# A change to a kernel

A Trainium2 kernel in raw Bass. Each change is traced through the code before it is run; then its result is given, and at the end why.

## The inputs

The reference program's inputs, by name, type and shape:

~~~text
x: float32 [64, 128, 512]
ctx_2048: float32 [64, 128, 512]
mask_BxS2_bk0: bool [64, 128]
L0_ffn_G: float32 [512, 8]
L0_ffn_gate_w: float32 [8, 64, 512]
L0_ffn_up_w: float32 [8, 64, 512]
L0_ffn_down_w: float32 [8, 512, 64]
L0_ffn_lora_A: float32 [8, 16, 512]
L0_ffn_lora_B: float32 [8, 512, 16]
~~~

## The kernel

This version passes the check below. Parts that the changes do not touch are left out, as marked.

~~~python
from contextlib import ExitStack
import numpy as np
import concourse.bass as bass
from concourse import mybir
F32 = mybir.dt.float32
F32R = mybir.dt.float32r
BF16 = mybir.dt.bfloat16
I32 = mybir.dt.int32
U32 = mybir.dt.uint32
U8 = mybir.dt.uint8
ALU = mybir.AluOpType
ACT = mybir.ActivationFunctionType
AX = mybir.AxisListType
B, S, D = 64, 128, 512
P = 128
KD = D // P
E, FE, R = 8, 64, 16
TOK = B * S
EPS = 1e-5
BIG = 1e30
SCALE = 1.0 / np.sqrt(float(D))
TB = 4
NB = B // TB
EP = E - 1
REGION = TOK + 2 * P
PADS = [REGION * e + P for e in range(EP)]
FIRST = [at + P for at in PADS]
NOWHERE = EP * REGION
ROWS = NOWHERE + P
XW, SHIFT, RSTD, W1, ROW1, W2, ROW2, TOKEN = 520, 512, 513, 514, 515, 516, 517, 518
ZW = D + XW
NQ = TOK // P + EP - 1
GU = 2 * FE + R
WE = KD * GU
Q = FE // 2
KG = 3 * Q
assert 2 * R == Q
BA = 11
KA = TB * BA - (EP - 1)
COVER = TB * BA + 2 * EP
KEPT = 64
assert COVER <= NQ
GP = 32
# ... lines 44 to 49 left out
RX, RC, RE = 11, 6, 16
assert RC % 2 == 0
CG, CT = D, D + E
# ... lines 53 to 55 left out
IDENT, BEFORE, BASE, ROW0, LAST0, IOTA, NEXT, PART, SIGN, LOW, IDS, STRIPS = np.cumsum(
    [0, P, P, 2 * E, 2 * E, 2 * E, E, SEG, 1, 1, 1, TB]).tolist()
NCONST = STRIPS + 2 * E
def xattn_moe(nc, x, cc, mask, wg, dn, g, consts, out):
    with ExitStack() as stack:
        def sb_of(held, name, shape, dt=F32):
            return held.enter_context(nc.sbuf_tensor(name, [P] + shape, dt))
        def sb(name, shape, dt=F32):
            return sb_of(stack, name, shape, dt)
        def sem(name):
            return stack.enter_context(nc.semaphore(name))
        def bank(name):
            return stack.enter_context(nc.psum_tensor(name, [P, 512], F32))
        bank0, bank1, bank2, bank3 = (bank(f"bank{i}") for i in range(4))
# ... lines 70 to 76 stand in the diff
        dn_a, dn_b = sb("dn_a", [E, WE], F32R), sb("dn_b", [E, WE], F32R)
        wg_flat, a_flat, b_flat = (w[:].rearrange("p e f -> p (e f)") for w in (wg_sb, dn_a, dn_b))
        g_sb, g_mean, avg = sb("g_sb", [KD, E]), sb("g_mean", [E]), sb("avg", [P])
# ... lines 80 to 86 stand in the diff
        t1 = sb("t1", [2, KG])
        z_own = sb("z_own", [RO, ZW])
        hT = sb("hT", [2, KD, P])
        th, gg = sb("th", [2, FE]), sb("gg", [2, KG])
        ggT_a, ggT_b = sb("ggT_a", [2, P], F32R), sb("ggT_b", [2, P], F32R)
        Z = 16
        counts, filled, n_blocks = sb("counts", [2, E], I32), sb("filled", [2, E], I32), sb("n_blocks", [2, E], I32)
        left_i, total127, filled128 = sb("left_i", [2, E], I32), sb("total127", [2, E]), sb("filled128", [2, E])
        n_left, scan = sb("n_left", [2, E]), [sb(f"scan{i}", [2, Z + SEG]) for i in range(2)]
        starts, past, picked = sb("starts", [2, SEG + 1]), sb("past", [2, SEG]), sb("picked", [2, SEG])
        row_at, jump, jumps = sb("row_at", [2, SEG + 1]), sb("jump", [2, SEG]), sb("jumps", [2])
        bounds, over = sb("bounds", [2, SEG + 1]), sb("over", [2])
        lanes, skip = sb("lanes", [2, COVER - KA], BF16), sb("skip", [2, COVER - KA], I32)
        expert, table, table_i = sb("expert", [2]), sb("table", [4]), sb("table_i", [4, NQ], I32)
        with ExitStack() as sweep:
            dn_hi = sb_of(sweep, "dn_hi", [2, D])
            x_sb = sb_of(sweep, "x_sb", [RX, D])
            cc_sb = sb_of(sweep, "cc_sb", [RC, CW])
# ... lines 105 to 111 stand in the diff
            prob, rowsum, rinv = sb_of(sweep, "prob", [2, S]), sb_of(sweep, "rowsum", [2, 1]), sb_of(sweep, "rinv", [2, 1])
            pT = sb_of(sweep, "pT", [2, S])
# ... lines 114 to 123 stand in the diff
            slot = q % RI
            return z_own[:, slot, :] if slot < RO else z_shared[:, slot - RO, :]
        x1_rows = nc.dram_tensor("x1_rows", (ROWS, XW), F32).ap()
        z_rows = nc.dram_tensor("z_rows", (ROWS, ZW), F32).ap()
        x_loaded = [sem(f"x_loaded{i}") for i in range(RX)]
        cc_loaded = [sem(f"cc_loaded{i}") for i in range(RC)]
        const_loaded, g_loaded, wg_loaded, dn_loaded, dn_hi_ready, dn_low_left, dn_ready = map(
# ... lines 131 to 150 stand in the diff
        lanes_done, skip_ready = sem("lanes_done"), sem("skip_ready")
        padded = [sem(f"padded{k}") for k in range(2)]
        row_loaded = [sem(f"row_loaded{i}") for i in range(RI)]
        row_left = [sem(f"row_left{i}") for i in range(RI)]
        h_ready, hT_done, hT_ready, gu_done, th_ready, t1_ready, gg_ready, ggT_done, hi_ready, lo_ready, again, y_done, z_ready = map(
            sem, ("h_ready", "hT_done", "hT_ready", "gu_done", "th_ready", "t1_ready", "gg_ready", "ggT_done", "hi_ready", "lo_ready",
                  "again", "y_done", "z_ready"))
        def dn_part(i):
            return (dn_a, dn_b)[i % 2][:, i // 2, 0:D]
        def left(q, ring):
            return 16 * (q // ring)
# ... lines 162 to 171 stand in the diff
            return 0 <= t - stage < B
        def in_tick(t, stage):
# ... lines 174 to 176 left out
        def _(sp):
# ... lines 178 to 181 left out
            def load_cc(n):
                if n >= RC:
                    sp.wait_ge(readout_done, n - RC + 1)
                sp.dma_start(cc_sb[:, n % RC, :], cc[n]).then_inc(cc_loaded[n % RC], 16)
# ... lines 186 to 191 left out
            load_cc(1)
            load_x(5)
            load_cc(2)
            load_x(6)
            load_cc(3)
            load_x(7)
            load_x(8)
# ... lines 199 to 217 stand in the diff
                first = sp.value_load(table_i[KEPT:KEPT + 1, 2 + k, at:at + 1], min_val=0, max_val=ROWS - P)
                if q >= RI:
# ... lines 220 to 224 left out
            def scattered(batches):
                for i in range(RE // TB):
                    sp.wait_ge(x1_scattered[i], all_left(batches, i, RE // TB) * TB)
# ... lines 228 to 230 left out
            sp.wait_ge(tabT_ready, 1)
# ... lines 232 to 250 left out
        def _(pe):
            def turn_x(n):
# ... lines 253 to 255 left out
                for k in range(KD):
                    mm = pe.transpose(xT_ps[:, k * P:(k + 1) * P], xn[:, n % 2, k * P:(k + 1) * P], ident)
                mm.then_inc(xT_done, 1)
            def by_feature(n, k, width):
                at = CT + k * (S + E)
                return cc_sb[:, n % RC, at:at + width]
            def scores(n):
# ... lines 263 to 271 left out
                for k in range(KD):
                    mm = pe.matmul(sc_ps[:, 0:S + E], xnT[:, n % 2, k, :], by_feature(n, k, S + E), start=False, stop=(k == KD - 1))
                mm.then_inc(scores_done, 1)
            def strips_by_g(i):
# ... lines 276 to 281 left out
                for k in range(0, KD, 2):
                    for j in range(4):
                        mm = pe.matmul(rd_ps[0][j * GP:(j + 1) * GP, 0:S], g_strip[:, k + j % 2, :], by_feature(2 * i + j // 2, k + j % 2, S),
# ... lines 285 to 289 left out
            def mean_g():
                pe.wait_ge(avg_set, 1)
                pe.wait_ge(g_loaded, 16)
                for k in range(KD):
                    mm = pe.matmul(pT_ps[:, GMEAN:GMEAN + E], avg[:], g_sb[:, k, :], start=(k == 0), stop=(k == KD - 1))
                mm.then_inc(mean_done, 1)
            def turn_prob(n):
# ... lines 297 to 299 left out
                pe.transpose(pT_ps[:, 0:S], prob[:, n % 2, :], ident).then_inc(pT_done, 1)
            def readout(n):
                pe.wait_ge(pT_ready, n + 1)
                pe.wait_ge(prod_ready, n // 2 + 1)
                if n >= 2:
                    pe.wait_ge(logit_ready, n - 1)
# ... lines 306 to 334 stand in the diff
                    at = TABLES + k * (hi - lo)
                    mm = pe.matmul(rt_ps[:, at:at + hi - lo], table[:, k:k + 1].broadcast_to([P, P]), ident[:, lo:hi], start=True, stop=True)
                mm.then_inc(tabT_done, 1)
            def warm_up(n):
                for _ in range(n):
                    pe.matmul(rd_ps[1][:, 512:512 + P], ones[:], ones[:], start=True, stop=True)
            pe.wait_ge(ones_set, 1)
# ... lines 342 to 344 left out
            pe.matmul(rt_ps[:, 0:B], any_sb[0:B, :].broadcast_to([B, P]), ident[0:B, 0:B], start=True, stop=True).then_inc(valid_done, 1)
            warm_up(WARM[1])
            for t in range(SWEEP):
                if in_sweep(t, 1):
# ... lines 349 to 368 left out
            def turn_h(q):
# ... lines 370 to 375 left out
                for k in range(KD):
                    mm = pe.transpose(hT_ps[q % 2][:, k * P:(k + 1) * P], rows_of(q)[:, k * P:(k + 1) * P], ident)
                mm.then_inc(hT_done, 1)
            def expert_at(q):
                k, at = divmod(q, NQ)
# ... lines 381 to 385 left out
            def gate_up(q, at):
# ... lines 387 to 389 left out
                for k in range(KD):
                    mm = pe.matmul(gu_ps[q % 2][:, 0:GU], hT[:, q % 2, k, :], wg_flat[:, bass.ds(at + k * GU, GU)], start=(k == 0), stop=(k == KD - 1))
# ... lines 392 to 408 left out
            for t in range(TICKS):
                turn, into, gated, back = (in_tick(t, i) for i in range(4))
# ... lines 411 to 424 left out
                if back is not None:
                    down(back, experts.pop(back))
                if t == RANKED:
                    rank(NB - 1)
                if t == SHARED:
                    total(NB)
                if t == TABLE:
                    turn_table(1, KA, NQ)
                if t == SKIP:
                    pe.wait_ge(tab_step, 49)
                    pe.wait_ge(tabT_ready, 2)
                    pe.matmul(rt_ps[:, OVER:OVER + 2 * (COVER - KA)], ones[:], lanes[:].rearrange("p k q -> p (k q)"), start=True, stop=True).then_inc(lanes_done, 1)
        @block.scalar
        def _(act):
            def keep_xT(n):
                act.wait_ge(xT_done, n + 1)
                if n >= 2:
# ... lines 442 to 448 left out
            def keep_part(n):
# ... lines 450 to 453 left out
                act.activation(xg[:, n % 2, :], sc_ps[:, S:S + E], ACT.Copy, scale=std1[:, m % 2, b:b + 1]).then_inc(part_ready, 1)
# ... lines 455 to 459 left out
            def keep_prod(i):
                slot = 2 * i % RC
                act.wait_ge(prod_done, i + 1)
# ... lines 463 to 469 stand in the diff
                               bias=norm[:, m % 2, 0, b, 0:1]).then_inc(xn_ready, 1)
            def down_hi(i):
                act.wait_ge(dn_loaded, 16 * (i + 1))
                if i >= 2:
                    act.wait_ge(dn_ready, i - 1)
                act.activation(dn_hi[:, i % 2, :].bitcast(F32R), dn_part(i).bitcast(F32), ACT.Copy, scale=const_sb[:, SIGN:SIGN + 1]).then_inc(dn_hi_ready, 1)
            def down_left(i):
                act.wait_ge(dn_hi_ready, i + 1)
                act.activation(dn_part(i).bitcast(F32), dn_part(i).bitcast(F32), ACT.Copy, scale=const_sb[:, LOW:LOW + 1]).then_inc(dn_low_left, 1)
# ... lines 479 to 498 left out
            act.copy(valid[:], rt_ps[:, 0:B]).then_inc(valid_ready, 1)
            act.wait_ge(valid_ready, 1)
            for t in range(SWEEP):
# ... lines 502 to 505 left out
                if in_sweep(t, 0):
                    keep_xT(t)
                if in_sweep(t, 1):
                    keep_part(t - 1)
                    softmax_exp(t - 1)
                if in_sweep(t, -1):
                    normalise_x(t + 1)
                if in_sweep(t, 1) and t % 2 == 1:
# ... lines 514 to 523 stand in the diff
                act.activation(row[:, 0:D], row[:, D:2 * D], ACT.Identity, scale=row[:, D + RSTD:D + RSTD + 1],
                               bias=row[:, D + SHIFT:D + SHIFT + 1]).then_inc(h_ready, 1)
# ... lines 526 to 542 left out
            for t in range(TICKS):
# ... lines 544 to 552 left out
                if t == SHARED - 1:
                    router_exp(NB - 1)
        @block.vector
        def _(dve):
            def stats_x(n):
                dve.wait_ge(x_loaded[n % RX], 16 * (n // RX + 1))
                if n >= 2:
                    dve.wait_ge(mv1_ready, n - 1)
# ... lines 561 to 570 stand in the diff
                dve.memset(bias[:], 0.0).then_inc(bias_ready, 1)
                dve.wait_ge(any_ready, 1)
                dve.wait_ge(bias_ready, 1)
                dve.tensor_scalar(bias[0:B, 0:S], mask_sb[0:B, :], any_sb[0:B, :], BIG, ALU.subtract, ALU.mult).then_inc(bias_ready, 1)
            def mask_scores(n):
# ... lines 576 to 578 left out
                dve.tensor_tensor_reduce(masked[:, n % 2, :], sc_ps[:, 0:S], zeros[:], -SCALE, 3e38, ALU.add, ALU.min,
# ... lines 580 to 585 left out
            def add_readout(n):
# ... lines 587 to 592 left out
                dve.scalar_tensor_tensor(out=xe[:, n % RE, 0:D], in0=rd_ps[n % 2][:, RD:RG], scalar=rinv[:, n % 2, :], in1=x_sb[:, n % RX, :],
                                         op0=ALU.mult, op1=ALU.add).then_inc(x1_ready, 1)
            def stats_x1(n):
                dve.wait_ge(x1_ready, n + 1)
                if n >= 2:
                    dve.wait_ge(mv2_ready, n - 1)
                dve.bn_stats(st2[:, n % 2, :], xe[:, n % RE, 0:D]).then_inc(st2_done, 1)
# ... lines 600 to 607 stand in the diff
                m, b = divmod(n, TB)
                dve.wait_ge(part_ready, n + 1)
# ... lines 610 to 613 left out
                dve.scalar_tensor_tensor(out=lg[:, m % 2, b, :], in0=rd_ps[n % 2][:, RG:RG + E], scalar=rinv[:, n % 2, :], in1=xg[:, n % 2, :],
                                         op0=ALU.mult, op1=ALU.add).then_inc(logit_ready, 1)
            def slots_of(m):
                at = TB * m % RE
                return slice(at, at + TB)
            def best(n):
                m, b = divmod(n, TB)
                dve.wait_ge(logit_ready, n + 1)
                if m >= 2 and b == 0:
                    dve.wait_ge(gap_step, 2 * (m - 1))
# ... lines 624 to 630 left out
            def choose_pair(m):
                first, second = which[:, m % 2, :, 0], which[:, m % 2, :, 1]
                dve.wait_ge(which_ready, TB * m + TB)
                if m >= 1:
                    dve.wait_ge(turn_step, 2 * m)
                    dve.wait_ge(hot_ready, m)
                dve.tensor_tensor(pair[:, :, 0], first, second, ALU.min)
                dve.tensor_tensor(pair[:, :, 1], first, second, ALU.max)
                dve.tensor_tensor(turned[:], first, second, ALU.is_gt).then_inc(pair_ready, 1)
# ... lines 640 to 647 stand in the diff
            def locate_place(m):
                counted = rt_ps[:, 0:TB * 2 * E]
                dve.wait_ge(count_done, m + 1)
# ... lines 651 to 657 stand in the diff
                with nc.allow_low_precision(reason="one row number and zeros, exact in float32"):
                    dve.tensor_reduce(xe[:, slots_of(m), ROW1:ROW2 + 1:2].bitcast(I32), place[:], AX.X, ALU.add).then_inc(row_ready, 1)
            def weigh_sum(m):
                dve.wait_ge(lexp_ready, m + 1)
                dve.tensor_reduce(lsum[:], lexp[:, :, 0:E], AX.X, ALU.add).then_inc(lsum_ready, 1)
            def weigh_inverse(m):
                dve.wait_ge(lsum_ready, m + 1)
                dve.reciprocal(linv[:], lsum[:]).then_inc(linv_ready, 1)
            def weigh_row(m):
                own = slots_of(m)
                dve.wait_ge(linv_ready, m + 1)
# ... lines 669 to 674 stand in the diff
                dve.wait_ge(mean_ready, 1)
                dve.tensor_tensor(g_strip[:, :, 0:E], g_sb[:], g_mean[:].rearrange("p (k e) -> p k e", k=1).broadcast_to([P, KD, E]), ALU.subtract).then_inc(g_centred, 1)
            EARLY, LATE = 4, 26
            q_here = const_sb[:, PART:PART + 1]
# ... lines 679 to 689 stand in the diff
                dve.tensor_scalar(scan[0][:, :, Z:Z + E], filled[:], 1.0, None, ALU.mult).then_inc(tab_step, 1)
# ... lines 691 to 697 stand in the diff
                dve.tensor_scalar(n_blocks[:], left_i[:], 7, None, ALU.logical_shift_right).then_inc(tab_step, 1)
                dve.wait_ge(tab_step, 19)
                dve.tensor_scalar(n_left[:], n_blocks[:], 1.0, None, ALU.mult).then_inc(tab_step, 1)
            def late_blocks():
                two, others = (scan[0][:, :, Z + i * E:Z + (i + 1) * E] for i in (1, 2))
                dve.tensor_scalar(scan[0][:, :, Z:Z + E], filled[:], 1.0, None, ALU.mult).then_inc(tab_step, 1)
                dve.wait_ge(tab_step, 20)
                dve.tensor_scalar(two, n_left[:], 2.0, None, ALU.min).then_inc(tab_step, 1)
                dve.scalar_tensor_tensor(out=starts[:, :, E:2 * E], in0=n_left[:], scalar=-float(P), in1=total127[:], op0=ALU.mult, op1=ALU.add).then_inc(tab_step, 1)
                dve.wait_ge(tab_step, 23)
                dve.tensor_tensor(others, n_left[:], two, ALU.subtract).then_inc(tab_step, 1)
                dve.tensor_tensor(starts[:, :, E:2 * E], starts[:, :, E:2 * E], per_pass(LAST0, E), ALU.add).then_inc(tab_step, 1)
                dve.wait_ge(tab_step, 25)
                dve.scalar_tensor_tensor(out=starts[:, :, 2 * E:SEG], in0=two, scalar=float(P), in1=starts[:, :, E:2 * E], op0=ALU.mult, op1=ALU.add).then_inc(tab_step, 1)
# ... lines 712 to 738 left out
            def overlap():
# ... lines 740 to 744 left out
                dve.tensor_tensor(jump[:], jump[:], past[:], ALU.mult).then_inc(tab_step, 1)
                dve.wait_ge(tab_step, 44)
                dve.tensor_reduce(over[:], jump[:], AX.X, ALU.add).then_inc(tab_step, 1)
            def overlap_lanes():
                dve.wait_ge(tab_step, 45)
                dve.wait_ge(table_ready, 4)
                dve.tensor_tensor(over[:], over[:], table[:, 2:4], ALU.subtract).then_inc(tab_step, 1)
                dve.wait_ge(tab_step, 46)
                dve.tensor_scalar(over[:], over[:], 0.0, float(P), ALU.max, ALU.min).then_inc(tab_step, 1)
                dve.wait_ge(tab_step, 47)
                for k in range(2):
                    dve.tensor_scalar(lanes[:, k, :], ident[:, KA:COVER], over[:, k:k + 1], None, ALU.mult).then_inc(tab_step, 1)
            def keep_skip():
                dve.wait_ge(lanes_done, 1)
                dve.tensor_scalar(skip[:].rearrange("p k q -> p (k q)"), rt_ps[:, OVER:OVER + 2 * (COVER - KA)], q_here, float(ROWS),
                                  ALU.is_gt, ALU.mult).then_inc(skip_ready, 1)
            def keep_table(i, lo, hi):
# ... lines 762 to 768 stand in the diff
            dve.memset(scan[1][:], 0.0).then_inc(tab_set, 1)
            dve.memset(starts[:], float(NOWHERE)).then_inc(tab_set, 1)
# ... lines 771 to 779 left out
            for t in range(SWEEP):
                if in_sweep(t, 1):
                    mask_scores(t - 1)
                if in_sweep(t, 2):
# ... lines 784 to 793 stand in the diff
                    choose_hot((t - 6) // TB)
                if in_sweep(t, 8) and (t - 8) % TB == 0:
                    locate_row((t - 8) // TB)
                if in_sweep(t, 9) and (t - 9) % TB == 0:
# ... lines 798 to 800 left out
                ahead = read_ahead(t)
# ... lines 802 to 809 left out
                for n in ahead[1:]:
                    stats_x(n)
                    mean_x(n)
                if t == 1:
                    dve.wait_ge(tab_set, 4)
                    dve.wait_ge(const_loaded, 16)
                    dve.tensor_copy(starts[:, :, 0:E], per_pass(ROW0, E)).then_inc(tab_set, 1)
# ... lines 817 to 822 stand in the diff
                if t == TALLY + 1:
                    filled_blocks()
# ... lines 825 to 862 left out
            def add_expert(q):
# ... lines 864 to 870 left out
                dve.scalar_tensor_tensor(out=row[:, D:2 * D], in0=y_ps[q % 2][:], scalar=row[:, weight:weight + 1], in1=row[:, D:2 * D],
                                         op0=ALU.mult, op1=ALU.add).then_inc(z_ready, 1)
            dve.memset(t1[:, :, Q:2 * Q], 2.0)
            for t in range(TICKS):
                into, part, back = (in_tick(t, i) for i in (1, 2, 3))
# ... lines 876 to 880 left out
                if back is not None:
                    add_expert(back)
                if t == RANKED + 1:
                    locate_place(NB - 1)
# ... lines 885 to 890 stand in the diff
                    late_counts()
                if t == SHARED + 2 * PACE:
# ... lines 893 to 901 left out
                if t == TABLE:
                    keep_table(1, KA, NQ)
# ... lines 904 to 906 left out
                    overlap_lanes()
                if t == SKIP:
# ... lines 909 to 962 stand in the diff
                pool.wait_ge(gap_step, 2 * m + 2)
                pool.wait_ge(pair_ready, m + 1)
                pool.tensor_tensor(lexp[:, :, E], lexp[:, :, 1], turned[:], ALU.mult).then_inc(turn_step, 1)
                pool.wait_ge(turn_step, 2 * m + 1)
                pool.tensor_tensor(lexp[:, :, E + 1], lexp[:, :, 1], lexp[:, :, E], ALU.subtract).then_inc(turn_step, 1)
# ... lines 968 to 974 stand in the diff
                                        bounds_check=ROWS - 1, oob_is_err=False).then_inc(x1_scattered[m % (RE // TB)], 16)
            def down_parts(i):
                pool.wait_ge(dn_low_left, i + 1)
                pool.tensor_tensor(dn_part(i), dn_part(i).bitcast(F32), dn_hi[:, i % 2, :], ALU.add).then_inc(dn_ready, 1)
# ... lines 979 to 987 left out
            pool.memset(ones[:], 1.0).then_inc(ones_set, 1)
            pool.memset(nhalf[:], -0.5).then_inc(set_up, 1)
            pool.memset(avg[:], 1.0 / D).then_inc(avg_set, 1)
            pool.memset(xe[:, :, TOKEN + 1:XW], 0.0)
            pool.memset(pad[:], 0.0).then_inc(pad_set, 1)
            pool.wait_ge(set_up, 1)
            for i in range(len(early)):
# ... lines 995 to 1000 stand in the diff
                    pool.wait_ge(x1_ready, min(t - 2, B))
# ... lines 1002 to 1019 stand in the diff
                    scatter_x1(B - TB + q // 3)
def kernel(x, ctx_2048, mask_BxS2_bk0, L0_ffn_G, L0_ffn_gate_w, L0_ffn_up_w, L0_ffn_down_w, L0_ffn_lora_A, L0_ffn_lora_B):
# ... lines 1022 to 1026 left out
    by_feature = ctx.transpose(0, 2, 1).reshape(B, KD, P, S).transpose(0, 2, 1, 3)
# ... lines 1028 to 1033 left out
    back = np.stack([np.concatenate([down[:Q], lora_b, lora_b, down[Q:], again], 0) for again in (down[:Q], down[Q:])], 1)
# ... lines 1035 to 1048 left out
    for j in range(4):
        at = STRIPS + j // 2 * E
# ... lines 1051 to 1058 left out
~~~

## The check

Each version is built for the chip and then run in the instruction-level simulator with its race detector on. The run must end, and the outputs must be finite and agree with the reference within bounds. A version can fail by a data race, a semaphore race, a deadlock, NaN or inf, wrong values, a read of memory that it has not written, or a refusal by the build. The simulator fills memory that was never written with NaN and refuses most reads of bytes that still belong to an earlier tile.

## Change 1, to the kernel above

~~~diff
--- before.py
+++ after.py
@@ -70,7 +70,7 @@
         rd_ps = [stack.enter_context(nc.psum_tensor(f"rd{i}", [P, 1024], F32)) for i in range(2)]
         RD, RG = 256, 768
         xT_ps, sc_ps, pT_ps, rt_ps = bank0, bank1, bank2, bank3
-        GMEAN, TOTAL, TABLES, OVER, PROD = 128, 64, 128, 320, 128
+        GMEAN, TABLES, OVER, PROD = 128, 128, 320, 128
         hT_ps, gu_ps = (bank0, bank1), (bank2, rd_ps[0][:, 512:1024])
         gT_ps, y_ps = rd_ps[0][:, 0:512], (rd_ps[1][:, 0:512], rd_ps[1][:, 512:1024])
         wg_sb = sb("wg_sb", [E, WE])
@@ -80,7 +80,7 @@
         g_strip, g_parts = sb("g_strip", [KD, GP]), sb("g_parts", [S])
         const_sb = sb("const_sb", [NCONST])
         ident = const_sb[:, IDENT:IDENT + P]
-        before, ones, tile_of = sb("before", [P], BF16), sb("ones", [P], BF16), sb("tile_of", [B], BF16)
+        before, after, ones, tile_of = sb("before", [P], BF16), sb("after", [P], BF16), sb("ones", [P], BF16), sb("tile_of", [B], BF16)
         base = sb("base", [2 * E], BF16)
         nhalf = sb("nhalf", [2, TB])
         pad, zeros = sb("pad", [ZW]), sb("zeros", [S])
@@ -105,7 +105,7 @@
             mask_sb, any_sb = sb_of(sweep, "mask_sb", [S], U8), sb_of(sweep, "any_sb", [1])
             bias, valid = sb_of(sweep, "bias", [S + E], BF16), sb_of(sweep, "valid", [B])
             st1, mv, var = sb_of(sweep, "st1", [2, 6]), sb_of(sweep, "mv", [2, 2, TB, 2]), sb_of(sweep, "var", [2, TB])
-            neg, norm = sb_of(sweep, "neg", [2, TB]), sb_of(sweep, "norm", [2, 2, TB, 2])
+            neg, norm = sb_of(sweep, "neg", [2, TB]), sb_of(sweep, "norm", [2, 1, TB, 2])
             std1, xg, lg = sb_of(sweep, "std1", [2, TB]), sb_of(sweep, "xg", [2, E]), sb_of(sweep, "lg", [2, TB, E])
             xn, xnT = sb_of(sweep, "xn", [2, D]), sb_of(sweep, "xnT", [2, KD, P])
             masked, rowmin = sb_of(sweep, "masked", [2, S]), sb_of(sweep, "rowmin", [2, 1])
@@ -114,10 +114,9 @@
             xe = sb_of(sweep, "xe", [RE, XW])
             st2 = sb_of(sweep, "st2", [2, 6])
             top, which = sb_of(sweep, "top", [2, TB, E]), sb_of(sweep, "which", [2, TB, E], U32)
-            sums = sb_of(sweep, "sums", [3, 2 * E])
             lexp, lsum, linv = sb_of(sweep, "lexp", [TB, E + 2]), sb_of(sweep, "lsum", [TB]), sb_of(sweep, "linv", [TB])
             pair, turned = sb_of(sweep, "pair", [TB, 2]), sb_of(sweep, "turned", [TB])
-            hot = sb_of(sweep, "hot", [2, TB + 1, 2 * E], BF16)
+            hot = sb_of(sweep, "hot", [2, TB, 2 * E], BF16)
             place = sb_of(sweep, "place", [TB, 2, E])
         z_shared = sb("z_shared", [RS, ZW])
         def rows_of(q):
@@ -131,20 +130,21 @@
             sem, ("const_loaded", "g_loaded", "wg_loaded", "dn_loaded", "dn_hi_ready", "dn_low_left", "dn_ready"))
         mask_loaded = sem("mask_loaded")
         set_up, ones_set, pad_set, before_ready = sem("set_up"), sem("ones_set"), sem("pad_set"), sem("before_ready")
-        st1_done, mv1_ready, norm_step, xn_ready = map(sem, ("st1_done", "mv1_ready", "norm_step", "xn_ready"))
+        st1_done, mv1_ready, early_step, norm_step, xn_ready = map(sem, ("st1_done", "mv1_ready", "early_step", "norm_step", "xn_ready"))
+        x_var_ready, x_scale_ready, x_norm_ready = map(sem, ("x_var_ready", "x_scale_ready", "x_norm_ready"))
         xT_done, xnT_ready, scores_done = map(sem, ("xT_done", "xnT_ready", "scores_done"))
         any_ready, valid_done, valid_ready, bias_ready = map(sem, ("any_ready", "valid_done", "valid_ready", "bias_ready"))
         masked_ready, prob_ready, rinv_ready = map(sem, ("masked_ready", "prob_ready", "rinv_ready"))
         pT_done, pT_ready, readout_done, x1_ready = map(sem, ("pT_done", "pT_ready", "readout_done", "x1_ready"))
-        st2_done, mv2_ready, kept_norm = map(sem, ("st2_done", "mv2_ready", "kept_norm"))
+        st2_done, mv2_ready = map(sem, ("st2_done", "mv2_ready"))
         avg_set, mean_done, mean_ready, g_centred = map(sem, ("avg_set", "mean_done", "mean_ready", "g_centred"))
         strips_done, strips_ready, prod_done, prod_ready, part_ready, logit_ready = map(
             sem, ("strips_done", "strips_ready", "prod_done", "prod_ready", "part_ready", "logit_ready"))
-        seen_step = sem("seen_step")
+        after_set = sem("after_set")
         top_ready, which_ready, pair_ready, gap_step, turn_step, lexp_ready, hot_ready = map(
             sem, ("top_ready", "which_ready", "pair_ready", "gap_step", "turn_step", "lexp_ready", "hot_ready"))
-        lsum_ready, linv_ready, count_done, place_ready, row_ready, seen_ready, token_ready, weight_ready = map(
-            sem, ("lsum_ready", "linv_ready", "count_done", "place_ready", "row_ready", "seen_ready", "token_ready", "weight_ready"))
+        lsum_ready, linv_ready, count_done, place_ready, row_ready, token_ready, weight_ready = map(
+            sem, ("lsum_ready", "linv_ready", "count_done", "place_ready", "row_ready", "token_ready", "weight_ready"))
         x1_scattered = [sem(f"x1_scattered{i}") for i in range(RE // TB)]
         total_done, tab_set, tab_step, table_ready, tabT_done, tabT_ready = map(
             sem, ("total_done", "tab_set", "tab_step", "table_ready", "tabT_done", "tabT_ready"))
@@ -162,10 +162,8 @@
         def all_left(n, slot, ring):
             return 16 * len(range(slot, n, ring))
         early = [(0, 1), (1, 2), (2, TB), (TB, TB + 2), (TB + 2, 2 * TB)]
-        def norm_steps(m):
-            return 5 * len(early) + 5 * (m + 1) - max(0, m + 3 - NB)
-        def x_norm_steps(n):
-            return next((5 * (i + 1) for i, (lo, hi) in enumerate(early) if n < hi), norm_steps(n // TB - 2))
+        def early_group(n):
+            return next(i for i, (lo, hi) in enumerate(early) if n < hi)
         def read_ahead(t):
             return {0: [], 1: [4, 5], 2: [6, 7], 3: [8, 9]}.get(t, [t + 6] if t + 6 < B else [])
         def in_sweep(t, stage):
@@ -199,19 +197,21 @@
             load_cc(4)
             load_x(9)
             load_x(10)
+            load_cc(5)
             sp.wait_ge(pad_set, 2)
             for n in range(5, B):
+                if n + 1 < B:
+                    load_cc(n + 1)
                 if n + 6 < B:
                     load_x(n + 6)
-                load_cc(n)
-                if n % 4 == 0 and n // 4 - 2 in range(E):
-                    e = n // 4 - 2
+                if n % 6 == 1 and (n - 7) // 6 in range(E):
+                    e = (n - 7) // 6
                     sp.dma_start(wg_sb[:, e, :], wg[:, e, :]).then_inc(wg_loaded, 16)
-                if n % 4 == 2 and n // 4 - 2 in range(E):
-                    at = (PADS + [NOWHERE])[n // 4 - 2]
+                if n % 6 == 4 and (n - 10) // 6 in range(E):
+                    at = (PADS + [NOWHERE])[(n - 10) // 6]
                     sp.dma_start(x1_rows[at:at + P, :], pad[:, D:ZW]).then_inc(padded[0], 16)
-                if n % 2 == 1 and (n - 9) // 2 in range(2 * E):
-                    i = (n - 9) // 2
+                if n % 3 == 0 and (n - 6) // 3 in range(2 * E):
+                    i = (n - 6) // 3
                     sp.dma_start(dn_part(i).bitcast(F32), dn[:, i % 2, i // 2, :]).then_inc(dn_loaded, 16)
             def load_block(q):
                 k, at = divmod(q, NQ)
@@ -306,29 +306,33 @@
                     pe.wait_ge(x1_ready, n - 1)
                 pe.matmul(rd_ps[n % 2][:, RD:512], pT[:, n % 2, :], cc_sb[:, n % RC, 0:512 - RD], start=True, stop=True)
                 pe.matmul(rd_ps[n % 2][:, 512:RG + E], pT[:, n % 2, :], cc_sb[:, n % RC, 512 - RD:CT], start=True, stop=True).then_inc(readout_done, 1)
+            def add_rest(m):
+                pe.wait_ge(place_ready, m + 1)
+                if m == 0:
+                    pe.wait_ge(after_set, 1)
+                counted, chosen = rt_ps[:, 0:TB * 2 * E], hot[:, m % 2, :, :].rearrange("p b f -> p (b f)")
+                mm = pe.matmul(counted, after[:], chosen, start=False, stop=False, skip_group_check=True)
+                for ahead in range(1, TB):
+                    mm = pe.matmul(counted[:, 0:(TB - ahead) * 2 * E], ones[:], chosen[:, ahead * 2 * E:], start=False, stop=(ahead == TB - 1), skip_group_check=True)
+                return mm
             def rank(m):
-                i, width = m % 2, 2 * E
-                counted = rt_ps[:, 0:TB * width]
+                counted, chosen = rt_ps[:, 0:TB * 2 * E], hot[:, m % 2, :, :].rearrange("p b f -> p (b f)")
                 pe.wait_ge(hot_ready, m + 1)
-                pe.wait_ge(seen_ready, m + 1)
                 if m == 0:
                     pe.wait_ge(before_ready, 3)
-                if m >= 1:
-                    pe.wait_ge(place_ready, m)
-                if m == BA:
+                    pe.matmul(counted, ones[:], base[:].rearrange("p (b f) -> p b f", b=1).broadcast_to([P, TB, 2 * E]), start=True, stop=False, skip_group_check=True)
+                elif m == BA:
                     pe.wait_ge(tab_step, 1)
+                else:
+                    add_rest(m - 1)
                 if m > BA:
                     pe.wait_ge(tabT_ready, 1)
-                chosen = hot[:, i, 0:TB, :].rearrange("p b f -> p (b f)")
-                pe.matmul(counted, ones[:], base[:].rearrange("p (b f) -> p b f", b=1).broadcast_to([P, TB, width]), start=True, stop=False)
-                pe.matmul(counted, before[:], chosen, start=False, stop=False)
+                mm = pe.matmul(counted, before[:], chosen, start=False, stop=False, skip_group_check=True)
                 for back in range(1, TB):
-                    pe.matmul(counted[:, back * width:], ones[:], chosen[:, 0:(TB - back) * width], start=False, stop=False)
-                pe.matmul(counted, ones[:], hot[:, i, TB:TB + 1, :].broadcast_to([P, TB, width]), start=False, stop=True).then_inc(count_done, 1)
+                    mm = pe.matmul(counted[:, back * 2 * E:], ones[:], chosen[:, 0:(TB - back) * 2 * E], start=False, stop=(back == TB - 1), skip_group_check=True)
+                mm.then_inc(count_done, 1)
             def total(m):
-                pe.wait_ge(seen_ready, m + 1)
-                pe.wait_ge(place_ready, m)
-                pe.matmul(rt_ps[:, TOTAL:TOTAL + 2 * E], ones[:], hot[:, m % 2, TB, :], start=True, stop=True).then_inc(total_done, 1)
+                add_rest(m - 1).then_inc(total_done, 1)
             def turn_table(i, lo, hi):
                 pe.wait_ge(table_ready, 2 * i + 2)
                 for k in range(4):
@@ -463,7 +467,10 @@
                 act.copy(cc_sb[:, slot:slot + 2, CG:CT], rd_ps[0][:, PROD:PROD + 2 * E].rearrange("p (n e) -> p n e", n=2)).then_inc(prod_ready, 1)
             def normalise_x(n):
                 m, b = divmod(n, TB)
-                act.wait_ge(norm_step, x_norm_steps(n))
+                if m < 2:
+                    act.wait_ge(early_step, 5 * early_group(n) + 5)
+                else:
+                    act.wait_ge(x_norm_ready, 2 * (m - 1))
                 if n >= 2:
                     act.wait_ge(xT_done, n - 1)
                 act.activation(xn[:, n % 2, :], x_sb[:, n % RX, :], ACT.Identity, scale=norm[:, m % 2, 0, b, 1:2],
@@ -514,10 +521,10 @@
                     keep_strips((t - 1) // 2)
                 if in_sweep(t, 8) and (t - 8) % TB == 0:
                     router_exp((t - 8) // TB)
-                if t % 2 == 1 and (t - 15) // 2 in range(2 * E):
-                    down_hi((t - 15) // 2)
-                if t % 2 == 0 and (t - 16) // 2 in range(2 * E):
-                    down_left((t - 16) // 2)
+                if t % 3 == 1 and (t - 10) // 3 in range(2 * E):
+                    down_hi((t - 10) // 3)
+                if t % 3 == 2 and (t - 11) // 3 in range(2 * E):
+                    down_left((t - 11) // 3)
             def normalise(q):
                 row = rows_of(q)
                 act.wait_ge(row_loaded[q % RI], 16 * (q // RI + 1))
@@ -561,10 +568,27 @@
                 dve.bn_stats(st1[:, n % 2, :], x_sb[:, n % RX, :]).then_inc(st1_done, 1)
             def mean_x(n):
                 m, b = divmod(n, TB)
-                if m >= 2:
-                    dve.wait_ge(norm_step, x_norm_steps(n - 2 * TB))
+                if m in (2, 3):
+                    dve.wait_ge(early_step, 5 * early_group(n - 2 * TB) + 5)
+                if m >= 4:
+                    dve.wait_ge(x_norm_ready, 2 * (m - 3))
                 dve.wait_ge(st1_done, n + 1)
                 dve.bn_aggr(mv[:, m % 2, 0, b, :], st1[:, n % 2, :]).then_inc(mv1_ready, 1)
+            def x_var(m):
+                dve.wait_ge(mv1_ready, TB * (m + 1))
+                if m >= 3:
+                    dve.wait_ge(x_scale_ready, m - 2)
+                    dve.wait_ge(x_norm_ready, 2 * (m - 2))
+                else:
+                    dve.wait_ge(early_step, 5 * len(early))
+                dve.tensor_scalar(var[:, 0, :], mv[:, m % 2, 0, :, 1], EPS, None, ALU.add).then_inc(x_var_ready, 1)
+            def x_norm(m):
+                dve.wait_ge(x_scale_ready, m - 1)
+                dve.wait_ge(x_var_ready, m - 1)
+                dve.wait_ge(part_ready, TB * (m - 1))
+                dve.scalar_tensor_tensor(out=norm[:, m % 2, 0, :, 0], in0=mv[:, m % 2, 0, :, 0], scalar=-1.0, in1=norm[:, m % 2, 0, :, 1],
+                                         op0=ALU.mult, op1=ALU.mult).then_inc(x_norm_ready, 1)
+                dve.tensor_tensor(std1[:, m % 2, :], var[:, 0, :], norm[:, m % 2, 0, :, 1], ALU.mult).then_inc(x_norm_ready, 1)
             def mask_rows():
                 dve.wait_ge(mask_loaded, 16)
                 dve.tensor_reduce(any_sb[0:B, :], mask_sb[0:B, :], AX.X, ALU.max).then_inc(any_ready, 1)
@@ -600,8 +624,7 @@
             def mean_x1(n):
                 m, b = divmod(n, TB)
                 if m >= 2:
-                    dve.wait_ge(norm_step, norm_steps(m - 2))
-                    dve.wait_ge(kept_norm, m - 1)
+                    dve.wait_ge(norm_step, 4 * (m - 1))
                 dve.wait_ge(st2_done, n + 1)
                 dve.bn_aggr(mv[:, m % 2, 1, b, :], st2[:, n % 2, :]).then_inc(mv2_ready, 1)
             def add_logits(n):
@@ -640,8 +663,8 @@
             def choose_hot(m):
                 dve.wait_ge(pair_ready, m + 1)
                 if m >= 2:
-                    dve.wait_ge(seen_ready, m)
-                dve.tensor_tensor(hot[:, m % 2, 0:TB, :].rearrange("p b (k e) -> p b k e", k=2),
+                    dve.wait_ge(count_done, m)
+                dve.tensor_tensor(hot[:, m % 2, :, :].rearrange("p b (k e) -> p b k e", k=2),
                                   pair[:].rearrange("p b (k o) -> p b k o", o=1).broadcast_to([P, TB, 2, E]),
                                   const_sb[:, IOTA:IOTA + E].rearrange("p (b k e) -> p b k e", b=1, k=1).broadcast_to([P, TB, 2, E]),
                                   ALU.is_equal).then_inc(hot_ready, 1)
@@ -651,7 +674,7 @@
                 dve.wait_ge(hot_ready, m + 1)
                 if m >= 1:
                     dve.wait_ge(row_ready, m)
-                dve.tensor_tensor(place[:].rearrange("p b k e -> p (b k e)"), counted, hot[:, m % 2, 0:TB, :].rearrange("p b f -> p (b f)"),
+                dve.tensor_tensor(place[:].rearrange("p b k e -> p (b k e)"), counted, hot[:, m % 2, :, :].rearrange("p b f -> p (b f)"),
                                   ALU.mult).then_inc(place_ready, 1)
             def locate_row(m):
                 dve.wait_ge(place_ready, m + 1)
@@ -669,6 +692,8 @@
                 dve.scalar_tensor_tensor(out=xe[:, own, W1:W2 + 1:2], in0=lexp[:, :, E:E + 2], scalar=0.5,
                                          in1=linv[:].rearrange("p (b o) -> p b o", o=1).broadcast_to([P, TB, 2]),
                                          op0=ALU.mult, op1=ALU.mult).then_inc(weight_ready, 1)
+            def number(m):
+                dve.tensor_scalar(xe[:, slots_of(m), TOKEN].bitcast(I32), const_sb[:, IDS:IDS + TB], float(TB * P * m), None, ALU.add).then_inc(token_ready, 1)
             def centre_g():
                 dve.wait_ge(mean_done, 1)
                 dve.tensor_copy(g_mean[:], pT_ps[:, GMEAN:GMEAN + E]).then_inc(mean_ready, 1)
@@ -679,11 +704,11 @@
             def per_pass(at, n):
                 return const_sb[:, at:at + 2 * n].rearrange("p (k e) -> p k e", k=2)
             def tally():
-                return rt_ps[:, TOTAL:TOTAL + 2 * E].rearrange("p (k e) -> p k e", k=2)
+                return rt_ps[:, 0:2 * E].rearrange("p (k e) -> p k e", k=2)
             def filled_blocks():
                 dve.wait_ge(tab_set, 5)
                 dve.wait_ge(total_done, 1)
-                dve.tensor_scalar(counts[:], tally(), 0.0, None, ALU.add).then_inc(tab_step, 1)
+                dve.tensor_tensor(counts[:], tally(), per_pass(ROW0, E), ALU.subtract).then_inc(tab_step, 1)
                 dve.wait_ge(tab_step, 1)
                 dve.tensor_scalar(filled[:], counts[:], 7, None, ALU.logical_shift_right).then_inc(tab_step, 1)
                 dve.wait_ge(tab_step, 2)
@@ -691,7 +716,7 @@
                 dve.tensor_scalar(filled128[:], filled[:], -float(P), None, ALU.mult).then_inc(tab_step, 1)
             def late_counts():
                 dve.wait_ge(total_done, 2)
-                dve.tensor_scalar(total127[:], tally(), float(P - 1), None, ALU.add).then_inc(tab_step, 1)
+                dve.tensor_tensor(total127[:], tally(), per_pass(LAST0, E), ALU.subtract).then_inc(tab_step, 1)
                 dve.wait_ge(tab_step, 17)
                 dve.tensor_tensor(left_i[:], total127[:], filled128[:], ALU.add).then_inc(tab_step, 1)
                 dve.wait_ge(tab_step, 18)
@@ -762,7 +787,6 @@
                 dve.wait_ge(tabT_done, i + 1)
                 dve.tensor_copy(table_i[KEPT:KEPT + 1, :, lo:hi],
                                 rt_ps[KEPT:KEPT + 1, TABLES:TABLES + 4 * (hi - lo)].rearrange("p (k q) -> p k q", k=4)).then_inc(tabT_ready, 1)
-            dve.memset(hot[:, 0, TB, :], 0.0).then_inc(seen_ready, 1)
             dve.memset(zeros[:], 0.0)
             dve.memset(g_strip[:, :, E:GP], 0.0).then_inc(g_centred, 1)
             dve.memset(scan[0][:], 0.0).then_inc(tab_set, 1)
@@ -784,10 +808,13 @@
                     row_weights(t - 2)
                 if in_sweep(t, 6) and (t - 6) % TB == 0:
                     choose_pair((t - 6) // TB)
+                if t % TB == 2 and t // TB + 1 in range(2, NB):
+                    x_norm(t // TB + 1)
                 if in_sweep(t, 8) and (t - 8) % TB == 0:
                     locate_place((t - 8) // TB)
                 if in_sweep(t, 9) and (t - 9) % TB == 0:
                     weigh_inverse((t - 9) // TB)
+                    number((t - 9) // TB)
                 if in_sweep(t, 3):
                     stats_x1(t - 3)
                 if in_sweep(t, 6) and (t - 6) % TB == 0:
@@ -817,6 +844,9 @@
                 if in_sweep(t, 2):
                     best(t - 2)
                     add_readout(t - 2)
+                if t % TB == 1 and t // TB + 1 in range(2, NB):
+                    x_var(t // TB + 1)
+                if in_sweep(t, 2):
                     which_best(t - 2)
                 if in_sweep(t, 8) and (t - 8) % TB == 0:
                     weigh_sum((t - 8) // TB)
@@ -885,6 +915,7 @@
                     locate_row(NB - 1)
                 if t == SHARED:
                     weigh_sum(NB - 1)
+                    number(NB - 1)
                     weigh_inverse(NB - 1)
                     weigh_row(NB - 1)
                 if t == SHARED + PACE:
@@ -909,54 +940,43 @@
                     keep_skip()
         @block.gpsimd
         def _(pool):
-            def steps(done, par, half, b):
-                pool.tensor_scalar(var[:, half, b], mv[:, par, half, b, 1], EPS, None, ALU.add).then_inc(norm_step, 1)
-                pool.tensor_scalar(neg[:, half, b], mv[:, par, half, b, 0], -1.0, None, ALU.mult).then_inc(norm_step, 1)
-                pool.wait_ge(norm_step, done + 2)
-                pool.tensor_tensor(norm[:, par, half, b, 1], var[:, half, b], nhalf[:, half, b], ALU.pow).then_inc(norm_step, 1)
-                pool.wait_ge(norm_step, done + 3)
-                pool.tensor_tensor(norm[:, par, half, b, 0], neg[:, half, b], norm[:, par, half, b, 1], ALU.mult).then_inc(norm_step, 1)
-                if half.start == 0:
-                    pool.tensor_tensor(std1[:, par, b], var[:, 0, b], norm[:, par, 0, b, 1], ALU.mult).then_inc(norm_step, 1)
             def early_norms(i):
                 lo, hi = early[i]
-                m, b = divmod(lo, TB)
+                m, b, done = lo // TB, slice(lo % TB, lo % TB + hi - lo), 5 * i
                 pool.wait_ge(mv1_ready, hi)
                 if i >= 1:
-                    pool.wait_ge(norm_step, 5 * i)
-                steps(5 * i, m % 2, slice(0, 1), slice(b, b + hi - lo))
+                    pool.wait_ge(early_step, done)
+                pool.tensor_scalar(var[:, 0, b], mv[:, m, 0, b, 1], EPS, None, ALU.add).then_inc(early_step, 1)
+                pool.tensor_scalar(neg[:, 0, b], mv[:, m, 0, b, 0], -1.0, None, ALU.mult).then_inc(early_step, 1)
+                pool.wait_ge(early_step, done + 2)
+                pool.tensor_tensor(norm[:, m, 0, b, 1], var[:, 0, b], nhalf[:, 0, b], ALU.pow).then_inc(early_step, 1)
+                pool.wait_ge(early_step, done + 3)
+                pool.tensor_tensor(norm[:, m, 0, b, 0], neg[:, 0, b], norm[:, m, 0, b, 1], ALU.mult).then_inc(early_step, 1)
+                pool.tensor_tensor(std1[:, m, b], var[:, 0, b], norm[:, m, 0, b, 1], ALU.mult).then_inc(early_step, 1)
+            def x_scale(m):
+                pool.wait_ge(x_var_ready, m - 1)
+                pool.wait_ge(xn_ready, TB * (m - 1))
+                pool.tensor_tensor(norm[:, m % 2, 0, :, 1], var[:, 0, :], nhalf[:, 0, :], ALU.pow).then_inc(x_scale_ready, 1)
             def norms(m):
                 own = slice(TB * m % RE, TB * m % RE + TB)
                 pool.wait_ge(mv2_ready, TB * m + TB)
-                pool.wait_ge(norm_step, norm_steps(m - 1))
-                if m + 2 < NB:
-                    pool.wait_ge(mv1_ready, TB * (m + 3))
-                    pool.wait_ge(xn_ready, TB * (m + 1))
-                    pool.wait_ge(part_ready, TB * (m + 1))
-                steps(norm_steps(m - 1), m % 2, slice(0 if m + 2 < NB else 1, 2), slice(0, TB))
-                pool.wait_ge(norm_step, norm_steps(m))
-                pool.tensor_scalar(xe[:, own, SHIFT:RSTD + 1], norm[:, m % 2, 1, :, :], 1.0, None, ALU.mult).then_inc(kept_norm, 1)
-                pool.tensor_scalar(xe[:, own, TOKEN].bitcast(I32), const_sb[:, IDS:IDS + TB], float(TB * P * m), None, ALU.add).then_inc(token_ready, 1)
-            def seen(m):
-                mine = hot[:, m % 2, :, :]
-                pool.wait_ge(hot_ready, m + 1)
                 if m >= 1:
-                    pool.wait_ge(count_done, m)
-                    pool.wait_ge(seen_step, 2 * m)
-                pool.tensor_tensor(sums[:, 0:2, :], mine[:, 0:2, :], mine[:, 2:4, :], ALU.add).then_inc(seen_step, 1)
-                pool.wait_ge(seen_step, 2 * m + 1)
-                pool.tensor_tensor(sums[:, 2, :], sums[:, 0, :], sums[:, 1, :], ALU.add).then_inc(seen_step, 1)
-                pool.wait_ge(seen_step, 2 * m + 2)
-                with nc.allow_low_precision(reason="counts of at most B tokens are exact in bf16"):
-                    pool.tensor_tensor(hot[:, 1 - m % 2, TB, :], sums[:, 2, :], mine[:, TB, :], ALU.add).then_inc(seen_ready, 1)
+                    pool.wait_ge(norm_step, 4 * m)
+                pool.tensor_scalar(var[:, 1, :], mv[:, m % 2, 1, :, 1], EPS, None, ALU.add).then_inc(norm_step, 1)
+                pool.tensor_scalar(neg[:, 1, :], mv[:, m % 2, 1, :, 0], -1.0, None, ALU.mult).then_inc(norm_step, 1)
+                pool.wait_ge(norm_step, 4 * m + 2)
+                pool.tensor_tensor(xe[:, own, RSTD], var[:, 1, :], nhalf[:, 1, :], ALU.pow).then_inc(norm_step, 1)
+                pool.wait_ge(norm_step, 4 * m + 3)
+                pool.tensor_tensor(xe[:, own, SHIFT], neg[:, 1, :], xe[:, own, RSTD], ALU.mult).then_inc(norm_step, 1)
             def gaps(m):
                 mine = top[:, m % 2, :, :]
-                pool.wait_ge(norm_step, norm_steps(m))
+                own = slice(TB * m % RE, TB * m % RE + TB)
+                pool.wait_ge(norm_step, 4 * m + 4)
                 if m >= 1:
                     pool.wait_ge(weight_ready, m)
                 pool.tensor_tensor(lexp[:, :, 0:E], mine, mine[:, :, 0:1].broadcast_to([P, TB, E]), ALU.subtract).then_inc(gap_step, 1)
                 pool.wait_ge(gap_step, 2 * m + 1)
-                pool.tensor_tensor(lexp[:, :, 0:E], lexp[:, :, 0:E], norm[:, m % 2, 1, :, 1:2].broadcast_to([P, TB, E]), ALU.mult).then_inc(gap_step, 1)
+                pool.tensor_tensor(lexp[:, :, 0:E], lexp[:, :, 0:E], xe[:, own, RSTD:RSTD + 1].broadcast_to([P, TB, E]), ALU.mult).then_inc(gap_step, 1)
             def rows_at(row, at):
                 return bass.IndirectOffsetOnAxis(ap=row[:, at:at + 1].bitcast(I32), axis=0)
             def turn_gaps(m):
@@ -968,7 +988,7 @@
             def scatter_x1(n):
                 m, row = n // TB, xe[:, n % RE, :]
                 pool.wait_ge(row_ready, m + 1)
-                pool.wait_ge(kept_norm, m + 1)
+                pool.wait_ge(norm_step, 4 * m + 4)
                 pool.wait_ge(token_ready, m + 1)
                 pool.wait_ge(weight_ready, m + 1)
                 pool.indirect_dma_start(out=x1_rows[:, :], out_offset=rows_at(row, ROW1), in_=row, in_offset=None,
@@ -995,6 +1015,7 @@
                 early_norms(i)
             pool.wait_ge(pad_set, 1)
             pool.wait_ge(const_loaded, 16)
+            pool.tensor_scalar(after[:], const_sb[:, BEFORE:BEFORE + P], -1.0, 1.0, ALU.mult, ALU.add).then_inc(after_set, 1)
             pool.tensor_scalar(pad[:, D + ROW2:D + TOKEN + 1].bitcast(I32), const_sb[:, PART:PART + 1].broadcast_to([P, 2]), float(ROWS), None, ALU.add).then_inc(pad_set, 1)
             for t in range(SWEEP):
                 if in_sweep(t, 10):
@@ -1002,18 +1023,18 @@
                     scatter_x1(t - 10)
                 if in_sweep(t, 6) and (t - 6) % TB == 0:
                     norms((t - 6) // TB)
+                if t % TB == 1 and t // TB + 1 in range(2, NB):
+                    x_scale(t // TB + 1)
                 if in_sweep(t, 7) and (t - 7) % TB == 0:
                     gaps((t - 7) // TB)
                     turn_gaps((t - 7) // TB)
-                    seen((t - 7) // TB)
-                if t % 2 == 1 and (t - 17) // 2 in range(2 * E):
-                    down_parts((t - 17) // 2)
+                if t % 3 == 0 and (t - 12) // 3 in range(2 * E):
+                    down_parts((t - 12) // 3)
             for n in range(SWEEP - 10, B - TB):
                 scatter_x1(n)
             norms(NB - 1)
             gaps(NB - 1)
             turn_gaps(NB - 1)
-            seen(NB - 1)
             for q in range(2 * NQ):
                 scatter_block(q)
                 if q % 3 == 2 and q // 3 in range(TB):
~~~

### Trace

1. The hunks in order.
- `TOTAL` goes; `after` (bf16) is added; `norm` loses its second half; `sums` goes; `hot` loses slot TB.
- Semaphores: `early_step`, `x_var_ready`, `x_scale_ready`, `x_norm_ready` and `after_set` come; `kept_norm`, `seen_step` and `seen_ready` go.
- SP: `load_cc(n + 1)` moves ahead of `load_x(n + 6)`; `wg`, pad and `dn` loads get strides 6, 6 and 3.
- PE: `add_rest` is new, and `rank` and `total` keep one running sum in `rt_ps[:, 0:64]`.
- ACT: `normalise_x` has new waits, and `down_hi`/`down_left` run every third tick.
- DVE: `x_var`, `x_norm` and `number` are new; `tally` reads columns 0:16 and subtracts `ROW0` or `LAST0`.
- Pool: `x_scale` is new, `norms` writes `xe` directly, `seen` goes, and `after` is built.

2. Load schedule. `wg` has n = 7, 13, ..., 49 for e = 0..7; pads n = 10..52; `dn` n = 6, 9, ..., 51 for i = 0..15, all under B = 64. `down_hi` runs at t = 10+3i, `down_left` at 11+3i, `down_parts` at 12+3i. `down_hi(2)` at t = 16 waits `dn_ready` 1, raised by Pool at t = 12. `load_cc(6)` waits `readout_done` 1, which frees slot 0. These close.

3. Do x norms have a cycle? `x_var(2)` on DVE at t = 5 needs `mv1_ready` 12; `read_ahead(5)` is [11], placed earlier in the tick. `x_scale(2)` needs `xn_ready` 4. `x_norm(2)` at t = 6 needs `part_ready` 4, and ACT's `keep_part(3)` is at t = 4. `normalise_x(8)` at t = 7 waits `x_norm_ready` 2. `mean_x(16)` at t = 10 also waits 2. The last, m = 15, sits at t = 57 and 58, and `normalise_x(60)` at t = 59 waits 28 = 2·14. No cycle.

4. Are `norm` and `var` reused too soon? `x_scale(m)` waits `xn_ready` 4(m-1), so the readers of m-2 are through. `x_norm(m)` is behind `x_scale_ready` and waits `part_ready` for `std1`. `x_var(3)` waits `x_norm_ready` 2, after the read of `var` for `std1`. Early groups end at `early_step` 25, which `x_var(2)` awaits. Closed.

5. `norms` increments `norm_step` four times per m, by Pool only, with waits 4m, 4m+2 and 4m+3. `gaps` and `scatter_x1` wait 4m+4, after `RSTD` and `SHIFT` are written. The slot's previous scatter is guarded where DVE rewrites `xe`, in lines left out, and `mv2_ready` follows that. `number` writes column 518 after `const_loaded`; `token_ready` counts it once per m. Closed as far as printed.

6. Is `hot` safe with two slots? `choose_hot(m)` waits `count_done` m, so `rank(m-1)` is complete. Its PE stream contains `add_rest(m-2)`, or for m-1 = BA the earlier `total(BA)`. The Trainium skill's TensorE page says matmuls complete in program order. Closed.

7. Arithmetic of the running sum. `rank(0)` puts `base` in all four 16-column groups with `start=True`, then `before` and the earlier batches. `add_rest` adds `after` = 1 - `before`, plus the later batches. Each group then holds base plus all TB batches, the right start for the next m. `after` is set on Pool before `after_set` 1, which `add_rest(0)` awaits. At m = BA = 11, `total(11)` performs `add_rest(10)`, and `rank(11)` rightly skips it. The formula is right while the bank accumulates.

8. Does anything clear the written bits between `rank(0)` and the last rank? All of `rt_ps` is `bank3`, 512 fp32, one 2 KiB bank. The `valid_done` matmul with `start=True` on columns 0:64 precedes `rank(0)` and is harmless. `turn_table` writes `rt_ps[:, at:...]` from TABLES = 128 with `start=True, stop=True`, its stationary operand broadcast to P columns, hence all four quadrants.
The Trainium skill's PSUM page says a first matmul clears the bits of the entire bank in every quadrant it writes, not only its own columns. Columns 0:64 keep data but lose their bits.

9. Does this fall before a later rank? `rank(12)` contains `if m > BA: pe.wait_ge(tabT_ready, 1)`. That is raised by `keep_table` after `tabT_done`, which the PE raises in `turn_table`. The PE queue would stand there for ever unless `turn_table(0)` came earlier in its stream. It depends on `total(BA)` through `total_done`, so it lies after `rank(10)`. Whether before or after `rank(11)`, it lies before `rank(12)`.

10. The consequence for the case after `rank(11)`. `add_rest(11)` begins with `pe.matmul(counted, after[:], chosen, start=False, ...)`. Bits clear means overwrite, so base and the counts of batches 0..43 vanish. `before` then adds onto that small remainder. `locate_place(12)` multiplies these by `hot`, and `ROW1`/`ROW2` become small ranks without `ROW0`, in colliding rows near 0. Batches 48..63 are certainly misplaced. If `turn_table(0)` preceded `rank(11)`, batches 44..47 are misplaced too.
`late_counts` subtracts `LAST0` from the same sum, so the second table is wrong as well. The earlier form reseeded with `base` and `start=True` on every rank and was immune. `skip_group_check=True` removes a check and does not restore the bits.

11. Is there a bank conflict too? In `rank(12)` the matmuls of `add_rest(11)` now precede the `tabT_ready` wait, so they may write bank 3 while `keep_table` reads it. They follow `hot_ready` 13 and `place_ready` 12 from DVE. Whether `keep_table(0)` is issued before `choose_hot(12)` at t = 54 depends on lines left out. This is possible but not settled.

12. Weighing. The lost partial sum is certain on every schedule, given the bank-wide clear. The conflict of step 11 would be met earlier but rests on an unseen tick. Rows misplaced this way might also expose unwritten rows of `x1_rows` as NaN, or yield odd block starts. The forecast is wrong values from the cleared accumulation, with a bank race as the runner-up.

Verdict before the run: it gives wrong values (chance of passing: 10 in 100).

### Result

The version failed with a data race.

~~~text
PsumBankConflict: PSUM bank conflict (core 0): PE WRITE(bank3) and the earlier DVE READ(bank3) both use PSUM bank 3, partitions 64-95, and nothing orders them: the earlier instruction is DVE instruction #793 and engine PE is only synchronized with DVE instructions through #791.
Prior Instruction I-17129 : DVE TensorCopy wait:S[tabT_done]>=1 out=[dt.int32@table_i_set+17920:[[280, 1], [70, 4], [1, 38]]] in=[dt.float32@bank3_set+32896:[[512, 1], [1, 152]]]  update:S[tabT_ready]++1
Current Instruction I-4356 :  PE Matmult wait:S[place_ready]>=12 out=[dt.float32@bank3_set:[[512, 128], [1, 64]]] in=[dt.bfloat16@hot_set+64:[[128, 128], [1, 64]], dt.bfloat16@after_set:[[128, 128], [1, 128]]] start_tensor_calc=False stop_tensor_calc=False tile_size=(128, 128) tile_position=(0, 0) 
~~~

## Trying a fix

Step 11 found the reported conflict: `add_rest(11)`, waiting `place_ready` 12, is the bank 3 write, and `keep_table(0)` the DVE read, #793. Step 8's bit clearing remains behind it. The repair must move the `tabT_ready` wait ahead and stop the first table's `start=True` clearing the sum's bits.

~~~diff
--- before.py
+++ after.py
@@ -325,7 +325,7 @@
                     pe.wait_ge(tab_step, 1)
                 else:
+                    if m > BA:
+                        pe.wait_ge(tabT_ready, 1)
                     add_rest(m - 1)
-                if m > BA:
-                    pe.wait_ge(tabT_ready, 1)
                 mm = pe.matmul(counted, before[:], chosen, start=False, stop=False, skip_group_check=True)
                 for back in range(1, TB):
@@ -338,5 +338,5 @@
                 for k in range(4):
                     at = TABLES + k * (hi - lo)
-                    mm = pe.matmul(rt_ps[:, at:at + hi - lo], table[:, k:k + 1].broadcast_to([P, P]), ident[:, lo:hi], start=True, stop=True)
+                    mm = pe.matmul(rt_ps[:, at:at + hi - lo], table[:, k:k + 1].broadcast_to([P, P]), ident[:, lo:hi], start=(i == 1), stop=True, skip_group_check=(i == 0))
                 mm.then_inc(tabT_done, 1)
             def warm_up(n):
~~~

`add_rest(11)` now follows the table read; `keep_table` needs nothing from it, so no cycle appears. `rank(0)` leaves bits clear from column 64 on, so the first table's four disjoint pieces in columns 128 to 279 overwrite without `start`, and the sum in 0:64 keeps its bits. The second table starts after `total(NB)`. The first table carries the same `skip_group_check=True` as the matmuls of the sum. The left-out lines remain the main risk, so a pass is likelier than not. Chance of passing: 72 in 100.

The patched version passed the check.

The run confirms that the patched version passes the check; it was not run on a chip. Moving the wait cures the conflict and gives up only the overlap of four `add_rest(11)` matmuls with the table read; the running sum stays. No run tested the `start=(i == 1)` hunk alone, so the cleared bits are not proven as a second fault. Its `skip_group_check` only leaves out a check: the first table adds nothing to the open sum, since its columns 128 to 279 lie apart from 0 to 63. That the second table follows `total(NB)` rests partly on left-out lines.

## Why change 1 failed

The deciding rule is in the Trainium skill's PSUM page: a TensorE write and a VectorE read of one bank and quadrant must not coincide, even at different columns. Before the change, the `tabT_ready` wait stood ahead of every matmul of `rank` past `BA`, and so protected the read. On a chip an overlap raises `PSUM_COLLISION` and spoils the read, so harm is possible (not run).

The trace in hindsight. Step 11 reached the place, then called the conflict unsettled, and step 12 put it below the lost sum. What went unchecked was the purpose of the wait: it was the only printed PE wait on `keep_table` before the one at `t == SKIP`, and the change put four matmuls into the same bank ahead of it. Neither `hot_ready` nor `place_ready` comes from `keep_table`, and by the message the read (#793) stands after the last DVE instruction that the PE was synchronized with (#791).

Step 12 also preferred a fault that shows in values to one met at the first matmul of `rank(12)`, where the detector stops.

Step 10's fault, bits cleared by `start=True` in `turn_table`, agrees with the PSUM page, though no run showed it. It understates the loss: what `rank(11)` had added for batches 44 to 47 goes as well. The patched version avoids it with `start=False` for the first table.

To carry over. When a change puts new matmuls at the head of a function, check that each wait guarding the PSUM bank, in the quadrants that they write, still comes before the first of them, or that another wait orders the other engine's access, whatever columns they write. A cleared accumulation and a bank conflict in one bank need ranking by which fault is reported first: the detector stops at the conflict, while a sum cleared under `skip_group_check=True`, as here, shows only in values.
